# A change to a kernel

A Trainium2 kernel in raw Bass. Each change is traced through the code before it is run; then its result is given, and at the end why.

## The inputs

The reference program's inputs, by name, type and shape:

~~~text
x: float32 [3125, 256]
src: int32 [50000]
dst: int32 [50000]
L0_gnn_weight: float32 [256, 256]
L0_gnn_attn_l: float32 [4, 64]
L0_gnn_attn_r: float32 [4, 64]
L0_ffn_attention_mask: float32 [8, 1, 1, 128]
L0_ffn_wr: float32 [256, 1]
L0_ffn_br: float32 [1]
L0_ffn_w1: float32 [256, 1024]
L0_ffn_b1: float32 [1024]
L0_ffn_w2: float32 [1024, 256]
L0_ffn_b2: float32 [256]
L1_gnn_W: float32 [256, 256]
L1_gnn_b: float32 [256]
L1_ffn_W_fx: float32 [256, 512]
L1_ffn_b_fx: float32 [512]
L1_ffn_W_x: float32 [256, 512]
L1_ffn_b_x: float32 [512]
L1_ffn_W_slice: float32 [64, 64]
L1_ffn_b_slice: float32 [64]
L1_ffn_W_q: float32 [64, 64]
L1_ffn_W_k: float32 [64, 64]
L1_ffn_W_v: float32 [64, 64]
L1_ffn_W_out: float32 [512, 256]
L1_ffn_b_out: float32 [256]
L1_ffn_temperature: float32 [1, 8, 1, 1]
L2_gnn_W: float32 [256, 256]
L2_gnn_b: float32 [256]
L2_ffn_router_w: float32 [8, 256]
L2_ffn_w1: float32 [8, 256, 256]
L2_ffn_b1: float32 [8, 256]
L2_ffn_w2: float32 [8, 256, 256]
L2_ffn_b2: float32 [8, 256]
L3_gnn_W: float32 [256, 8, 32]
L3_gnn_att_src: float32 [8, 32]
L3_gnn_att_dst: float32 [8, 32]
L3_gnn_bias: float32 [256]
L3_ffn_Wr: float32 [256, 8]
L3_ffn_br: float32 [8]
L3_ffn_W1: float32 [8, 256, 512]
L3_ffn_b1: float32 [8, 512]
L3_ffn_W2: float32 [8, 512, 256]
L3_ffn_b2: float32 [8, 256]
L3_ffn_gamma: float32 [256]
L3_ffn_beta: float32 [256]
~~~

## The kernel

This version passes the check below. Parts that the changes do not touch are left out, as marked.

~~~python
import concourse.bass as bass
from concourse import mybir
from contextlib import ExitStack
F32 = mybir.dt.float32
I32 = mybir.dt.int32
BF16 = mybir.dt.bfloat16
ALU = mybir.AluOpType
ACT = mybir.ActivationFunctionType
AX = mybir.AxisListType
ds = bass.ds
P = 128
D = 256
KB = D // P
N_NODES = 3125
N_EDGES = 50000
NT = (N_NODES + P - 1) // P
REST = N_NODES - (NT - 1) * P
CH = 5
NC = NT // CH
CW = CH * P
HALF = CW // 2
ROW = 264
ET = 392
SLOTS = 416
GRP = 8
NG = 4
# ... lines 27 to 29 left out
KSEL = 1561
# ... lines 31 to 34 left out
AHEAD = 5
def tiles_before(st):
    return NT * ORDER.index(st)
def rows_before(st):
    return NT * GNNS.index(st)
class Chain:
    def __init__(self, sem):
        self.sem, self.done, self.turn = sem, 0, 0
    def mark(self, ins):
        ins.then_inc(self.sem, 1)
        self.done += 1
    def sync(self, eng):
        eng.wait_ge(self.sem, self.turn + self.done)
    def step(self, eng, ins):
        self.mark(ins)
        self.sync(eng)
    def enter(self, i, per):
        self.turn, self.first = i * per, self.done
    def leave(self, n, per):
        assert self.done - self.first == per, (self.done - self.first, per)
        self.done, self.turn = self.first + n * per, 0
def build(nc, a, out):
    ctx = ExitStack()
    with ctx:
# ... lines 59 to 61 left out
        def sem(name):
            if name not in sems:
                sems[name] = ctx.enter_context(nc.semaphore(name))
            return sems[name]
        X = sb("X", [P, NT * D])
        ACC = sb("ACC", [P, NT * ROW])
        BIG = sb("BIG", [P, 12800])
        XS = sb("XS", [P, CH * D])
# ... lines 70 to 74 left out
        OH = sb("OH", [P, 2 * GRP * P])
        SRCI = sb("SRCI", [P, SLOTS + GRP * NG], I32)
        DREL = sb("DREL", [P, SLOTS + GRP * NG])
        IDX = sb("IDX", [P, NG * GRP], I32)
        WROW = sb("WROW", [1, 512], I32)
        IDENT = sb("IDENT", [P, P])
        ONES = sb("ONES", [P, P])
# ... lines 82 to 85 left out
        LOWER = sb("LOWER", [P, P])
# ... lines 87 to 93 left out
        T1 = sb("T1", [P, NT])
        T2 = sb("T2", [P, NT])
        DINV = sb("DINV", [P, NT])
        SMALL = sb("SMALL", [P, 6 * 200])
        IDN = sb("IDN", [P, 2 * NT], I32)
        SLI = sb("SLI", [P, 4], I32)
        SLF = sb("SLF", [P, 16])
        TMP = sb("TMP", [P, 2 * ROW])
        COEF = sb("COEF", [P, NT])
        CSTB = sb("CSTB", [P, 13 * D])
        B1 = sb("B1", [P, 16])
        PB = [ctx.enter_context(nc.psum_tensor(f"PB{i}", [P, 512], F32)) for i in range(8)]
        table = nc.dram_tensor("table", (NT * P, ROW), F32, kind="Internal").ap()
        wtab = nc.dram_tensor("wtab", (1, NT * P), F32, kind="Internal").ap()
        G = BIG[:, 0:BODY * ROW]
        RANKROW = BIG[:, 5120:5120 + NT * P]
        JUNK = BIG[:, 5120 + NT * P:5120 + 2 * NT * P]
        HT = BIG[:, 0:8 * CW]
# ... lines 112 to 117 left out
        ob = OH[:, 0:HB * P].bitcast(BF16)
        oa = TMP[:, 0:HB * NT].bitcast(BF16)
# ... lines 120 to 124 left out
        def tile(buf, t, w=D, stride=D):
            return buf[:, ds(t * stride, w)]
# ... lines 127 to 134 left out
        LBIAS = CSTB[:, 9 * D:11 * D]
        SWT = BIG[:, :]
        VW, MO, MM = ACC[0:64, 0:2048], ACC[0:64, 2048:3072], ACC[:, 4096:5120]
        TOKT = XS[:, 0:1024]
        NORM, RN, RNB, KT, VT = SW[0:1, 0:512], SW[0:1, 512:1024], SW[0:64, 512:1024], SW[0:64, 1024:1536], SW[0:64, 1536:2048]
        TOK, QT, ATT, ATTT = XT[0:64, 0:512], XT[0:64, 512:1024], SW[0:64, 0:512], SW[0:64, 2048:2560]
        ROUTER = CSTB[:, 12 * D:12 * D + 16]
        B2D = ACC[0:8 * CH, 0:CH * D]
        COMBW = SMALL[:, 960:960 + P]
        COMB = COMBW[:, 0:8 * CH]
        COMBT = SMALL[0:8 * CH, 800:800 + P]
        AD = SMALL[:, 0:16 * NT]
        OH4, OHT = WA, WB
        WHEAD = sb("WHEAD", [1, 512], I32)
# ... lines 149 to 154 stand in the diff
            sp.dma_start(dst2, a["dst"].rearrange("(p c) -> p c", p=P)).then_inc(sem("ld_dst"), 16)
            sp.wait_ge(sem("x_padded"), 1)
            sp.dma_start(X[:, 0:(NT - 1) * D].rearrange("p (t c) -> p t c", c=D),
                         a["x"][0:(NT - 1) * P, :].rearrange("(t p) c -> p t c", p=P)).then_inc(sem("ld_x"), 16)
            sp.dma_start(X[0:REST, (NT - 1) * D:NT * D], a["x"][(NT - 1) * P:N_NODES, :]).then_inc(sem("ld_x"), 16)
            with nc.allow_non_contiguous_dma(reason="edge index columns"):
                sp.dma_start(IDN[:, 0:NT], a["dst"][0:NT * P].rearrange("(t p) -> p t", p=P)).then_inc(sem("ld_idn"), 16)
# ... lines 162 to 164 left out
            sp.dma_start(CSTB[:, 0:D], a["L0_gnn_attn_l"].rearrange("h d -> (h d)").partition_broadcast(P)).then_inc(sem("ld_w0"), 16)
            sp.dma_start(CSTB[:, D:2 * D], a["L0_gnn_attn_r"].rearrange("h d -> (h d)").partition_broadcast(P)).then_inc(sem("ld_w0"), 16)
            def store_table(st):
                for c in range(NC):
                    sp.wait_ge(sem("rows"), rows_before(st) + AHEAD + (c + 1) * CH)
                    sp.dma_start(table[c * CW:(c + 1) * CW, :].rearrange("(t p) c -> p t c", p=P),
                                 ACC[:, c * CH * ROW:(c + 1) * CH * ROW].rearrange("p (t c) -> p t c", c=ROW)).then_inc(sem("table_stored"), 16)
                    sp.wait_ge(sem("table_stored"), (GNNS.index(st) * NC + c + 1) * 16)
# ... lines 173 to 177 left out
            sp.dma_start(CSTB[:, 2 * D:3 * D], a["L0_ffn_b2"].partition_broadcast(P)).then_inc(sem("ld_f0"), 16)
            sp.dma_start(CSTB[:, 3 * D:4 * D], a["L0_ffn_wr"].rearrange("a b -> (a b)").partition_broadcast(P)).then_inc(sem("ld_f0"), 16)
            sp.dma_start(SLF[:, 15:16], a["L0_ffn_br"].partition_broadcast(P)).then_inc(sem("ld_f0"), 16)
            sp.wait_ge(sem("f0_scoreT"), 1)
            sp.dma_start(wtab.rearrange("a (t p) -> (a t) p", p=P), TMP[0:NT, 0:P]).then_inc(sem("f0_wtab"), 16)
            sp.wait_ge(sem("f0_wtab"), 16)
            sp.dma_start(RANKROW, wtab.rearrange("a b -> (a b)").partition_broadcast(P)).then_inc(sem("f0_rankrow"), 16)
            for n, name in ((4, "L1_gnn_b"), (5, "L2_gnn_b"), (6, "L3_gnn_bias"), (7, "L3_ffn_gamma"), (8, "L3_ffn_beta")):
                sp.dma_start(CSTB[:, n * D:(n + 1) * D], a[name].partition_broadcast(P)).then_inc(sem("ld_bias"), 16)
# ... lines 187 to 217 left out
            sp.dma_start(CSTB[:, 0:D], a["L3_gnn_att_src"].rearrange("h d -> (h d)").partition_broadcast(P)).then_inc(sem("ld_w3"), 16)
            sp.dma_start(CSTB[:, D:2 * D], a["L3_gnn_att_dst"].rearrange("h d -> (h d)").partition_broadcast(P)).then_inc(sem("ld_w3"), 16)
# ... lines 220 to 223 left out
            for k in range(2):
# ... lines 225 to 232 left out
                sp.dma_start(CSTB[:, k * D:(k + 1) * D], one("L3_ffn_b2").rearrange("e c -> (e c)").partition_broadcast(P)).then_inc(sem("ld_f3"), 16)
            sp.wait_ge(sem("finished"), 1)
            sp.dma_start(out[0:(NT - 1) * P, :].rearrange("(t p) c -> p t c", p=P),
                         X[:, 0:(NT - 1) * D].rearrange("p (t c) -> p t c", c=D)).then_inc(sem("stored"), 16)
            sp.dma_start(out[(NT - 1) * P:N_NODES, :], X[0:REST, (NT - 1) * D:NT * D]).then_inc(sem("stored"), 16)
            sp.wait_ge(sem("stored"), 32)
        @block.gpsimd
        def _(g):
# ... lines 241 to 256 left out
            g.wait_ge(sem("table_stored"), 16 * NC)
            g.wait_ge(sem("ld_idn"), 32)
            for t in range(NT):
                g.indirect_dma_start(out=BIG[:, t * ROW:(t + 1) * ROW], out_offset=None, in_=table,
                                     in_offset=bass.IndirectOffsetOnAxis(ap=IDN[:, t:t + 1], axis=0)).then_inc(sem("g0_gathered"), 16)
                g.indirect_dma_start(out=ACC[:, t * ROW:(t + 1) * ROW], out_offset=None, in_=table,
                                     in_offset=bass.IndirectOffsetOnAxis(ap=IDN[:, NT + t:NT + t + 1], axis=0)).then_inc(sem("g0_gathered"), 16)
            def gather_slots(tb, st):
                g.wait_ge(sem("table_stored"), (GNNS.index(tb) + 1) * NC * 16)
# ... lines 266 to 268 left out
                with g.Fori(0, TURNS) as i:
                    for q in range(NG):
                        n = i * BODY + q * GRP
                        r = (q + 2) % NG
                        g.wait_ge(sem(f"{st}_mm"), BODY + n - GRP)
                        g.wait_ge(sem(f"{st}_ix"), i * NG + q + 1)
                        g.tensor_copy(IDX[:, r * GRP:(r + 1) * GRP], SRCI[:, ds(n + 2 * GRP, GRP)]).then_inc(sem(f"{st}_ix"), 1)
                        for k in range(q * GRP, (q + 1) * GRP):
                            g.indirect_dma_start(out=G[:, k * ROW:(k + 1) * ROW], out_offset=None, in_=table,
                                                 in_offset=bass.IndirectOffsetOnAxis(ap=IDX[:, k:k + 1], axis=0)).then_inc(sem(f"{st}_in{q}"), 16)
                g.wait_ge(sem(f"{st}_ix"), TURNS * NG + 2)
# ... lines 280 to 282 left out
            for k in range(GRP):
                g.indirect_dma_start(out=G[:, k * ROW:(k + 1) * ROW], out_offset=None, in_=table,
                                     in_offset=bass.IndirectOffsetOnAxis(ap=IDX[:, k:k + 1], axis=0)).then_inc(sem("a3_in0"), 16)
        @block.tensor
        def _(pe):
# ... lines 288 to 293 left out
            with pe.Fori(0, ET // (2 * HB)) as i:
# ... lines 295 to 302 left out
            pe.matmul(PB[6][:, 0:NT], ONES[:, :], T1[:, :], start=True, stop=True).then_inc(sem("totals"), 1)
# ... lines 304 to 309 left out
            def turn(st, c, j):
                n = c * CH + j
                pe.wait_ge(sem("xs"), tiles_before(st) + n + 1)
                pe.wait_ge(sem("xt"), tiles_before(st) + AHEAD + n + 1 - (1 if j == 0 else 2))
                for b in range(KB):
                    mm = pe.transpose(PB[j % 2][:, b * P:(b + 1) * P], XS[:, j * D + b * P:j * D + (b + 1) * P], IDENT[:, :])
                mm.then_inc(sem("tp"), 1)
            def project(st, width):
                pe.sem_inc(sem(f"{st}_mm"), AHEAD)
                with pe.Fori(0, NC) as c:
                    for j in range(CH):
                        turn(st, c, j)
                    for j in range(CH):
                        n = c * CH + j
                        pe.wait_ge(sem("xt"), tiles_before(st) + AHEAD + n + 1)
                        pe.wait_ge(sem("rows"), rows_before(st) + AHEAD + n + 1 - CH)
                        for b in range(KB):
                            mm = pe.matmul(PB[2 + j][:, 0:width], XT[:, b * CW + j * P:b * CW + (j + 1) * P],
                                           WG[:, b * GW:b * GW + width], start=(b == 0), stop=(b == KB - 1))
                        mm.then_inc(sem(f"{st}_mm"), 1)
            pe.wait_ge(sem("g0_weights"), 1)
# ... lines 331 to 339 stand in the diff
                        pe.wait_ge(sem(f"{st}_act"), AHEAD + n + 1 - 2)
                        for s in range(2):
                            for b in range(KB):
# ... lines 343 to 348 stand in the diff
                        pe.wait_ge(sem(f"{st}_out"), AHEAD + n + 1 - (1 if j == 0 else 2))
                        for h in range(8):
# ... lines 351 to 356 stand in the diff
            pe.wait_ge(sem("f0_scoreT"), 1)
            ffn("f0", WA, WB)
            def sum_slots(st, width):
                pe.sem_inc(sem(f"{st}_mm"), BODY)
                with pe.Fori(0, TURNS) as i:
                    for q in range(NG):
                        pe.wait_ge(sem(f"{st}_in{q}"), 16 * GRP * (i + 1))
                        pe.wait_ge(sem(f"{st}_oh"), i * NG + q + 1)
                        for k in range(GRP):
                            n = i * BODY + q * GRP + k
                            pe.wait_ge(sem(f"{st}_acc"), BODY + n + 1 - GRP)
                            pe.matmul(PB[k][:, 0:width], OH[:, ((q % 2) * GRP + k) * P:((q % 2) * GRP + k + 1) * P],
                                      G[:, (q * GRP + k) * ROW:(q * GRP + k) * ROW + width], start=True, stop=True).then_inc(sem(f"{st}_mm"), 1)
# ... lines 370 to 372 left out
            def slices(st):
# ... lines 374 to 385 left out
                for k in (4, 5):
                    pe.matmul(PB[k][:, :], ONES[:, :], TMP[:, 0:512], start=True, stop=False, skip_group_check=True)
                pe.matmul(PB[6][0:1, :], ONES[:, 0:1], TMP[:, 0:512], start=True, stop=False, skip_group_check=True)
                with pe.Fori(0, NC) as c:
                    for j in range(CH):
                        turn(st, c, j)
                    for j in range(CH):
                        n = c * CH + j
                        pe.wait_ge(sem("xt"), tiles_before(st) + AHEAD + n + 1)
# ... lines 395 to 399 left out
                    for j in range(CH):
# ... lines 401 to 403 left out
                        for b in range(KB):
                            pe.matmul(PB[4 + b][:, :], XS[:, j * D + b * P:j * D + (b + 1) * P], w, start=False, stop=False, skip_group_check=True)
# ... lines 406 to 410 left out
                for k in (4, 5):
                    pe.matmul(PB[k][:, :], ONES[:, :], TMP[:, 0:512], start=False, stop=True, skip_group_check=True)
                pe.matmul(PB[6][0:1, :], ONES[:, 0:1], TMP[:, 0:512], start=False, stop=True, skip_group_check=True).then_inc(sem(f"{st}_sums"), 1)
                pe.wait_ge(sem(f"{st}_norm"), 1)
                for h in range(8):
                    o = slice(h * 64, h * 64 + 64)
# ... lines 417 to 425 left out
                for h in range(8):
                    o = slice(h * 64, h * 64 + 64)
# ... lines 428 to 445 left out
                with pe.Fori(0, NC) as c:
# ... lines 447 to 455 left out
                    for j in range(CH):
                        n = c * CH + j
                        pe.wait_ge(sem(f"{st}_out"), AHEAD + n + 1 - (1 if j == 0 else 2))
# ... lines 459 to 465 left out
            def experts(st):
                pe.sem_inc(sem(f"{st}_hid"), AHEAD)
                with pe.Fori(0, NC) as c:
                    pe.wait_ge(sem(f"{st}_b2"), AHEAD + c)
                    for j in range(CH):
                        turn(st, c, j)
                    pe.wait_ge(sem("xt"), tiles_before(st) + AHEAD + c * CH + CH)
# ... lines 473 to 477 left out
                    def hidden(e):
                        for h in range(KB):
# ... lines 480 to 484 left out
                            mm.then_inc(sem(f"{st}_hid"), 1)
                    def outputs(e):
                        pe.wait_ge(sem(f"{st}_act"), AHEAD + (c * 8 + e) * 2 + 2)
                        for j in range(CH):
                            pe.wait_ge(sem(f"{st}_out"), AHEAD + (c * 8 + e) * CH + j + 1 - 2)
# ... lines 490 to 507 left out
            def sum_attended(st):
                regs = [pe.alloc_register(f"{st}_win{k}") for k in range(GRP)]
                def turned(g, r, first):
                    pe.wait_ge(sem(f"{st}_oh"), g + 1)
                    for s in range(2):
                        if not first:
                            pe.wait_ge(sem(f"{st}_tpc"), 2 * g + s - 1)
                        for k in range(4):
                            o = (r * GRP + s * 4 + k) * P
                            mm = pe.transpose(PB[4 + s][:, k * P:(k + 1) * P], OH4[:, o:o + P], IDENT[:, :])
                        mm.then_inc(sem(f"{st}_turned"), 1)
                def terms(g, r, n0):
                    pe.wait_ge(sem(f"{st}_tpc"), 2 * g + 2)
                    pe.wait_ge(sem(f"{st}_z"), g)
                    pe.load(regs, WHEAD[0:1, ds(n0, GRP)] if not isinstance(n0, int) else WHEAD[0:1, n0:n0 + GRP])
                    for k in range(GRP):
                        w = pe.snap(regs[k], min_val=0, max_val=(NT - 1) * 8)
                        mm = pe.matmul(PB[6 + r % 2][:, k * 16:k * 16 + 16].rearrange("p (a h) -> p a h", a=2), OHT[:, ((r % 2) * GRP + k) * P:((r % 2) * GRP + k + 1) * P],
                                       AD.rearrange("p (a n) -> p a n", a=2)[:, :, ds(w, 8)], start=True, stop=True)
                    mm.then_inc(sem(f"{st}_ad"), 1)
                pe.sem_inc(sem(f"{st}_mm"), BODY)
                turned(0, 0, True)
                pe.wait_ge(sem("g3_ad"), 1)
                turned(1, 1, False)
                terms(0, 0, 0)
# ... lines 533 to 542 stand in the diff
                                      G[:, (q * GRP + k) * ROW:(q * GRP + k + 1) * ROW], start=True, stop=True).then_inc(sem(f"{st}_mm"), 1)
            pe.wait_ge(sem("g3_weights"), 1)
            project("g3", 272)
            pe.wait_ge(sem("g3_umax"), 1)
            pe.transpose(PB[0][0:8, 0:P], SMALL[:, 800:808], IDENT[:, :]).then_inc(sem("g3_uT"), 1)
            pe.wait_ge(sem("g3_udiag"), 1)
            pe.matmul(PB[0][:, 0:8], ONES[0:8, :], SMALL[0:8, 816:824], start=True, stop=True).then_inc(sem("g3_u"), 1)
            sum_attended("a3")
            pe.wait_ge(sem("f3_stats"), 1)
            for b in range(KB):
                for t in range(NT):
                    pe.matmul(PB[b][:, 0:1], X[:, t * D + b * P:t * D + (b + 1) * P], RSTD[:, t:t + 1], start=(t == 0), stop=False)
# ... lines 555 to 558 left out
            for b in range(KB):
                mm = pe.matmul(PB[2][:, 0:8], OH[:, b * P:(b + 1) * P], WR[:, b * 8:b * 8 + 8], start=(b == 0), stop=(b == KB - 1))
# ... lines 561 to 564 left out
        def _(act):
# ... lines 566 to 568 left out
            def ln_root(st):
                act.wait_ge(sem("var"), ORDER.index(st) + 1)
                act.activation(T1[:, :], VAR[:, :], ACT.Sqrt).then_inc(sem("std"), 1)
            def to_xt(st, c, j):
                act.wait_ge(sem("tp"), tiles_before(st) + AHEAD + c * CH + j + 1)
                act.activation(XT[:, :].rearrange("p (b n) -> p b n", b=KB)[:, :, j * P:(j + 1) * P],
                               PB[j % 2][:, 0:D].rearrange("p (b n) -> p b n", b=KB), ACT.Copy).then_inc(sem("xt"), 1)
            def project(st):
                with act.Fori(0, NC) as c:
                    for j in range(CH):
                        act.wait_ge(sem(f"{st}_mm"), AHEAD + c * CH + j + 1 - CH)
# ... lines 580 to 595 stand in the diff
            act.activation(ADS[:, 0:4 * NT], ADS[:, 0:4 * NT], ACT.Exp).then_inc(sem("g0_exp"), 1)
            ln_root("f0")
            act.wait_ge(sem("f0_scoreP"), 1)
            act.activation(TMP[0:NT, 0:P], PB[2][0:NT, 0:P], ACT.Copy).then_inc(sem("f0_scoreT"), 1)
            ffn("f0", ACT.Gelu_apprx_tanh)
            ln_root("g1")
            project("g1")
            def slices(st):
                act.sem_inc(sem(f"{st}_swt"), AHEAD)
                with act.Fori(0, NC) as c:
                    for j in range(CH):
                        act.wait_ge(sem(f"{st}_lg"), AHEAD + c * CH + j + 1 - CH)
                        to_xt(st, c, j)
                    for j in range(CH):
# ... lines 610 to 612 left out
                        act.activation(w, w, ACT.Exp).then_inc(sem(f"{st}_exp"), 1)
# ... lines 614 to 617 left out
                act.activation(ATT, ATT, ACT.Exp, scale=0.125).then_inc(sem(f"{st}_exp2"), 1)
                act.sem_inc(sem(f"{st}_ob"), AHEAD)
                with act.Fori(0, NC) as c:
# ... lines 621 to 626 left out
            def to_swt(st, n):
                act.wait_ge(sem(f"{st}_tok"), AHEAD + n + 1)
                act.activation(SWT.rearrange("p (b n) -> p b n", b=4)[:, :, ds(n * P, P)], PB[7][:, :].rearrange("p (b n) -> p b n", b=4),
# ... lines 630 to 637 left out
            with act.Fori(0, NC) as c:
                act.wait_ge(sem(f"{st}_hid"), AHEAD + c * 16)
                for j in range(CH):
                    to_xt(st, c, j)
                act.wait_ge(sem(f"{st}_sub"), c + 1)
                act.activation(COMB, COMB, ACT.Exp).then_inc(sem(f"{st}_exp"), 1)
                for h in range(16):
                    act.wait_ge(sem(f"{st}_hid"), AHEAD + c * 16 + h + 1)
                    for s in range(2):
                        ins = act.activation(HT[:, (h % 4) * CW + s * HALF:(h % 4) * CW + (s + 1) * HALF], PB[2 + 2 * (h % 2) + s][:, 0:HALF],
                                             ACT.Gelu, bias=B1[:, h:h + 1])
                    ins.then_inc(sem(f"{st}_act"), 1)
# ... lines 650 to 657 left out
            def exps(g, r):
                act.wait_ge(sem(f"{st}_z"), g + 2)
                act.activation(G[:, r * GRP * ROW:(r + 1) * GRP * ROW].rearrange("p (k c) -> p k c", c=ROW)[:, :, D:D + 8],
                               TMP[:, (r % 2) * 64:(r % 2 + 1) * 64].rearrange("p (k h) -> p k h", k=GRP), ACT.Exp).then_inc(sem(f"{st}_exp"), 1)
# ... lines 662 to 664 left out
            with act.Fori(0, TURNS) as i:
                for q in range(NG):
# ... lines 667 to 678 left out
            act.activation(T1[:, :], VAR[:, :], ACT.Sqrt).then_inc(sem("std"), 1)
        @block.vector
        def _(v):
            line = dvec
            v.sem_inc(sem("rows"), AHEAD)
            v.memset(X[:, (NT - 1) * D:NT * D], 0.0).then_inc(sem("x_padded"), 1)
# ... lines 685 to 694 left out
            with v.Fori(0, ET // (2 * HB)) as i:
                for r in range(2):
# ... lines 697 to 700 left out
                    v.tensor_tensor(oa[:, r * HB * NT:(r + 1) * HB * NT].rearrange("p (k n) -> p k n", k=HB),
                                    IOTAB[:, 0:NT].unsqueeze(1).to_broadcast([P, HB, NT]),
                                    dhib[:, ds(i * 2 * HB + r * HB, HB)].unsqueeze(2).to_broadcast([P, HB, NT]),
                                    ALU.is_equal).then_inc(sem("h_onehot"), 1)
            v.wait_ge(sem("hist"), 1)
            v.tensor_copy(T1[:, :], PB[7][:, 0:NT]).then_inc(sem("hist_sb"), 1)
# ... lines 707 to 728 left out
            for k in range(4):
                ins = v.tensor_scalar(slot_dstf[:, k * P:(k + 1) * P], slot_dstf[:, k * P:(k + 1) * P], SLF[:, k:k + 1], None, ALU.subtract)
            ins.then_inc(sem("slot_rows"), 1)
# ... lines 732 to 738 left out
            def ln_stats(st):
                with v.Fori(0, NT) as t:
                    v.bn_stats(tile(ST6, t, 6, 6), tile(X, t)).then_inc(sem("bn"), 1)
                moments(st)
            def moments(st):
                v.wait_ge(sem("bn"), tiles_before(st) + NT)
# ... lines 745 to 752 left out
                v.scalar_tensor_tensor(VAR[:, :], T2[:, :], 1.0 / D, T1[:, :], ALU.mult, ALU.add).then_inc(sem("var"), 1)
                v.wait_ge(sem("std"), ORDER.index(st) + 1)
                line.step(v, v.reciprocal(RSTD[:, :], T1[:, :]))
# ... lines 756 to 758 left out
            def ln_apply(st, c, j, keep):
                t = c * CH + j
                v.wait_ge(sem("tp"), tiles_before(st) + AHEAD + t + 1 - CH)
                v.tensor_scalar(XS[:, j * D:(j + 1) * D], tile(X, t), MEAN[:, ds(t, 1)], RSTD[:, ds(t, 1)],
                                ALU.subtract, ALU.mult).then_inc(sem("xs"), 1)
                if keep:
                    line.mark(v.tensor_scalar(tile(X, t), tile(X, t), ONEP[:, ds(t, 1)], NMR[:, ds(t, 1)], ALU.mult, ALU.add))
            def attention_columns(dst, left, right, w, done):
                for b in range(KB):
                    for k, vec in ((0, left), (1, right)):
                        line.step(v, v.tensor_tensor(TMP[:, 0:D], WG[:, b * GW:b * GW + D], vec, ALU.mult))
                        line.step(v, v.tensor_reduce(dst(b, k), TMP[:, 0:D].rearrange("p (h d) -> p h d", h=w), AX.X, ALU.add))
# ... lines 771 to 776 left out
            attention_columns(lambda b, k: WG[:, b * GW + D + 4 * k:b * GW + D + 4 * k + 4], CSTB[:, 0:D], CSTB[:, D:2 * D], 4, "g0_weights")
            def project(st, width, scaled):
                with v.Fori(0, NC) as c:
                    for j in range(CH):
                        ln_apply(st, c, j, False)
                    for j in range(CH):
                        t = c * CH + j
                        v.wait_ge(sem(f"{st}_mm"), AHEAD + t + 1)
                        if scaled:
                            ins = v.tensor_scalar(tile(ACC, t, width, ROW), PB[2 + j][:, 0:width], DINV[:, ds(t, 1)], None, ALU.mult)
                        else:
                            ins = v.tensor_copy(tile(ACC, t, min(width, ROW), ROW), PB[2 + j][:, 0:min(width, ROW)])
                            if width > ROW:
                                ins = v.tensor_copy(AD[:, ds(t * 8, 8)], PB[2 + j][:, ROW:width])
                        ins.then_inc(sem("rows"), 1)
            project("g0", ROW, False)
            v.wait_ge(sem("g0_gathered"), 16 * 2 * NT)
            heads = lambda buf: buf.rearrange("p (t c) -> p t c", c=ROW)
            al = ADS[:, 0:4 * NT].rearrange("p (t h) -> p t h", h=4)
            z2 = SMALL[:, 200:200 + 4 * NT].rearrange("p (t h) -> p t h", h=4)
            line.step(v, v.tensor_tensor(al, heads(ACC[:, :])[:, :, D:D + 4], heads(BIG[:, 0:NT * ROW])[:, :, D + 4:D + 8], ALU.add))
            line.step(v, v.tensor_scalar(z2, al, 0.01, None, ALU.mult))
            line.step(v, v.tensor_tensor(al, al, z2, ALU.max))
            line.step(v, v.tensor_reduce(T1[:, :], al, AX.X, ALU.max))
            v.tensor_tensor(al, al, T1[:, :].unsqueeze(2).to_broadcast([P, NT, 4]), ALU.subtract).then_inc(sem("g0_logit"), 1)
            v.wait_ge(sem("g0_exp"), 1)
            line.step(v, v.tensor_reduce(T1[:, :], al, AX.X, ALU.add))
            line.step(v, v.reciprocal(T2[:, :], T1[:, :]))
            line.step(v, v.tensor_tensor(T2[:, :], T2[:, :], MASK[:, :], ALU.mult))
            line.step(v, v.tensor_tensor(al, al, T2[:, :].unsqueeze(2).to_broadcast([P, NT, 4]), ALU.mult))
            per = 3
            with v.Fori(0, NT) as t:
                line.enter(t, per)
                line.step(v, v.tensor_tensor(TMP[:, 0:D].rearrange("p (h d) -> p h d", h=4), tile(BIG, t, D, ROW).rearrange("p (h d) -> p h d", h=4),
                                             ADS[:, ds(t * 4, 4)].unsqueeze(2).to_broadcast([P, 4, 64]), ALU.mult))
                line.step(v, v.tensor_reduce(TMP[:, D:D + 64], TMP[:, 0:D].rearrange("p (h d) -> p d h", h=4), AX.X, ALU.add))
                line.mark(v.tensor_tensor(tile(X, t).rearrange("p (h d) -> p h d", h=4), tile(X, t).rearrange("p (h d) -> p h d", h=4),
                                          TMP[:, D:D + 64].unsqueeze(1).to_broadcast([P, 4, 64]), ALU.add))
            line.leave(NT, per)
            line.sync(v)
            ln_stats("f0")
            v.wait_ge(sem("ld_f0"), 16 * 6)
            per = 2
            with v.Fori(0, NT) as t:
                line.enter(t, per)
                line.step(v, v.tensor_scalar(TMP[:, 0:D], tile(X, t), MEAN[:, ds(t, 1)], RSTD[:, ds(t, 1)], ALU.subtract, ALU.mult))
                line.step(v, v.scalar_tensor_tensor(TMP[:, D:2 * D], TMP[:, 0:D], 1.0, CSTB[:, 3 * D:4 * D], ALU.mult, ALU.mult, accum_out=T1[:, ds(t, 1)]))
            line.leave(NT, per)
            line.sync(v)
# ... lines 826 to 859 stand in the diff
                    v.tensor_tensor(OH[:, half * GRP * P:(half + 1) * GRP * P].rearrange("p (k n) -> p k n", k=GRP),
                                    IOTA[:, :].unsqueeze(1).to_broadcast([P, GRP, P]),
                                    DREL[:, ds(first, GRP)].unsqueeze(2).to_broadcast([P, GRP, P]), ALU.is_equal).then_inc(sem(f"{st}_oh"), 1)
                onehot(0, 0)
                regs = [v.alloc_register(f"{st}_row{k}") for k in range(GRP)]
                with v.Fori(0, TURNS) as i:
                    for q in range(NG):
# ... lines 867 to 869 left out
                        v.load(regs, WROW[0:1, ds(n0, GRP)])
                        for k in range(GRP):
                            row = v.snap(regs[k], min_val=0, max_val=(NT - 1) * ROW)
                            v.wait_ge(sem(f"{st}_mm"), BODY + n0 + k + 1)
                            v.wait_ge(sem(f"{st}_acc"), BODY + n0 + k)
                            dst = ACC[:, ds(row, width)]
# ... lines 876 to 879 left out
            def gcn(st, sums, bias):
                ln_stats(st)
                project(st, D, True)
                v.wait_ge(sem("table_stored"), (GNNS.index(st) + 1) * NC * 16)
                v.wait_ge(sem("rows"), rows_before(st) + AHEAD + NT)
                sum_slots(sums, D)
                per = 2
                v.wait_ge(sem("ld_bias"), 16 * 5)
                with v.Fori(0, NT) as t:
                    line.enter(t, per)
                    line.step(v, v.scalar_tensor_tensor(TMP[:, 0:D], tile(ACC, t, D, ROW), DINV[:, ds(t, 1)], bias, ALU.mult, ALU.add))
                    line.step(v, v.scalar_tensor_tensor(tile(X, t), TMP[:, 0:D], 0.0, tile(X, t), ALU.max, ALU.add))
                line.leave(NT, per)
                line.sync(v)
            gcn("g1", "a1", CSTB[:, 4 * D:5 * D])
# ... lines 895 to 897 left out
            line.mark(v.tensor_copy(BXR.rearrange("p (h n) -> p h n", h=8), BX.unsqueeze(2).to_broadcast([64, 8, P])))
            line.mark(v.memset(TMP[:, 0:512], 0.0))
# ... lines 900 to 905 left out
            line.mark(v.tensor_tensor(g8(WXS[:, 0:512]), g8(PB[0][:, :]), rt, ALU.mult))
            line.mark(v.tensor_tensor(g8(WXS[:, 512:1024]), g8(PB[1][:, :]), rt, ALU.mult))
# ... lines 908 to 911 left out
            per = 3 * CH
            with v.Fori(0, NC) as c:
                line.enter(c, per)
                for j in range(CH):
                    v.wait_ge(sem(f"{st}_tok"), AHEAD + c * CH + j + 1 - CH)
                    ln_apply(st, c, j, False)
                def shift(j):
# ... lines 919 to 923 left out
                    line.step(v, v.tensor_reduce(SMALL[:, j * 8:j * 8 + 8], g8(w), AX.X, ALU.max))
                    v.tensor_tensor(g8(w), g8(w), SMALL[:, j * 8:j * 8 + 8].unsqueeze(2).to_broadcast([P, 8, 64]), ALU.subtract).then_inc(sem(f"{st}_sub"), 1)
                def normalise(j):
# ... lines 927 to 929 left out
                    v.wait_ge(sem(f"{st}_exp"), n + 1)
                    line.step(v, v.tensor_reduce(sm, g8(w), AX.X, ALU.add))
                    line.step(v, v.reciprocal(sm, sm))
                    v.tensor_scalar(sm, sm, MASK[:, ds(n, 1)], None, ALU.mult).then_inc(sem(f"{st}_rs"), 1)
# ... lines 934 to 969 left out
            for k in range(4):
                line.mark(v.tensor_copy(MM[0:64, k * D:(k + 1) * D], PB[k][0:64, 0:D]))
                ins = v.tensor_copy(MO[:, k * D:(k + 1) * D], PB[k][0:64, D:2 * D])
            ins.then_inc(sem(f"{st}_mout"), 1)
            v.sem_inc(sem(f"{st}_out"), AHEAD)
            with v.Fori(0, NC) as c:
                for j in range(CH):
                    n = c * CH + j
                    v.wait_ge(sem(f"{st}_y"), AHEAD + n + 1)
                    v.tensor_tensor(tile(X, n), tile(X, n), PB[4 + j % 2][:, 0:D], ALU.add).then_inc(sem(f"{st}_out"), 1)
            v.wait_ge(sem(f"{st}_out"), AHEAD + NT)
# ... lines 981 to 993 left out
            v.memset(ACC[:, 0:CH * D], 0.0).then_inc(sem(f"{st}_b2zero"), 1)
            ln_stats(st)
            v.wait_ge(sem("ld_m2"), 16 * 9)
            v.sem_inc(sem(f"{st}_out"), AHEAD)
# ... lines 998 to 1003 left out
            per = CH + 22
            with v.Fori(0, NC) as c:
# ... lines 1006 to 1009 left out
                line.step(v, v.tensor_reduce(BEST, r8(PB[1][:, 0:8 * CH]), AX.X, ALU.max))
                v.tensor_tensor(r8(COMB), r8(PB[1][:, 0:8 * CH]), wide(BEST), ALU.subtract).then_inc(sem(f"{st}_sub"), 1)
                v.wait_ge(sem(f"{st}_exp"), c + 1)
                line.step(v, v.tensor_reduce(TOT, r8(COMB), AX.X, ALU.add))
# ... lines 1014 to 1025 left out
                for e in range(8):
                    for j in range(CH):
                        n = (c * 8 + e) * CH + j
                        v.wait_ge(sem(f"{st}_y"), n + 1)
                        v.wait_ge(sem(f"{st}_out"), AHEAD + n + 1 - CH)
                        v.scalar_tensor_tensor(tile(X, c * CH + j), PB[6 + (e * CH + j) % 2][:, 0:D], COMB[:, j * 8 + e:j * 8 + e + 1], tile(X, c * CH + j),
                                               ALU.mult, ALU.add).then_inc(sem(f"{st}_out"), 1)
# ... lines 1033 to 1035 left out
                v.wait_ge(sem(f"{st}_out"), AHEAD + (c + 1) * 8 * CH)
                for k in range(3):
                    w = min(512, CH * D - k * 512)
                    xx = X[:, ds(c * CH * D + k * 512, w)]
                    ins = v.tensor_tensor(xx, xx, PB[k][:, 0:w], ALU.add)
                ins.then_inc(sem(f"{st}_b2"), 1)
                v.wait_ge(sem(f"{st}_b2"), AHEAD + c + 1)
            line.leave(NC, per)
# ... lines 1044 to 1048 left out
            attention_columns(lambda b, k: WG[:, b * GW + D + 8 * k:b * GW + D + 8 * k + 8], CSTB[:, 0:D], CSTB[:, D:2 * D], 8, "g3_weights")
# ... lines 1050 to 1052 left out
            line.step(v, v.tensor_reduce(UM, ACC[:, :].rearrange("p (t c) -> p c t", c=ROW)[:, D:D + 8, :], AX.X, ALU.max))
            v.sem_inc(sem(f"{st}_umax"), 1)
            v.wait_ge(sem(f"{st}_uT"), 1)
            line.step(v, v.tensor_reduce(SMALL[0:8, 808:809], PB[0][0:8, 0:P], AX.X, ALU.max))
# ... lines 1057 to 1064 left out
            v.wait_ge(sem("table_stored"), (GNNS.index(st) + 1) * NC * 16)
            line.step(v, v.memset(ACC[:, :], 0.0))
# ... lines 1067 to 1069 left out
            def onehot(r, first):
                v.tensor_tensor(OH4[:, r * GRP * P:(r + 1) * GRP * P].rearrange("p (k n) -> p k n", k=GRP),
                                IOTA[:, :].unsqueeze(1).to_broadcast([P, GRP, P]),
                                DREL[:, ds(first, GRP)].unsqueeze(2).to_broadcast([P, GRP, P]), ALU.is_equal).then_inc(sem(f"{st}_oh"), 1)
            def logits(g, r, gathered):
                v.wait_ge(sem(f"{st}_in{r}"), gathered)
                v.wait_ge(sem(f"{st}_ad"), g + 1)
                rows = G[:, r * GRP * ROW:(r + 1) * GRP * ROW].rearrange("p (k c) -> p k c", c=ROW)
                terms = PB[6 + r % 2][:, 0:16 * GRP].rearrange("p (k c) -> p k c", c=16)
                z, low = r8(TMP[:, (r % 2) * 64:(r % 2 + 1) * 64]), r8(TMP[:, 128:192])
                line.step(v, v.tensor_tensor(z, rows[:, :, D:D + 8], terms[:, :, 0:8], ALU.add))
# ... lines 1081 to 1097 stand in the diff
                line.enter(i, per * NG)
                for q in range(NG):
                    g = i * NG + q
# ... lines 1101 to 1111 stand in the diff
                        dst = ACC[:, ds(row, ROW)]
                        v.tensor_tensor(dst, dst, PB[k % 4][:, 0:ROW], ALU.add).then_inc(sem(f"{st}_acc"), 1)
            line.leave(TURNS, per * NG)
            v.wait_ge(sem(f"{st}_acc"), BODY + SLOTS)
            for r in regs:
                v.free_register(r)
            DEN = SMALL[:, 400:400 + 8 * NT]
            line.step(v, v.tensor_scalar(h8(DEN), ACC[:, :].rearrange("p (t c) -> p t c", c=ROW)[:, :, D:D + 8], 1e-16, None, ALU.add))
            line.step(v, v.reciprocal(DEN, DEN))
            per = 3
            with v.Fori(0, NT) as t:
                line.enter(t, per)
                line.step(v, v.tensor_tensor(TMP[:, 0:D].rearrange("p (h d) -> p h d", h=8), tile(ACC, t, D, ROW).rearrange("p (h d) -> p h d", h=8),
                                             DEN[:, ds(t * 8, 8)].unsqueeze(2).to_broadcast([P, 8, 32]), ALU.mult))
                line.step(v, v.tensor_tensor(TMP[:, 0:D], TMP[:, 0:D], CSTB[:, 6 * D:7 * D], ALU.add))
                line.step(v, v.scalar_tensor_tensor(tile(X, t), TMP[:, 0:D], 0.0, tile(X, t), ALU.max, ALU.add))
            line.leave(NT, per)
# ... lines 1129 to 1131 left out
            v.tensor_reduce(SMALL[:, 0:1], NMR[:, :], AX.X, ALU.add).then_inc(sem(f"{st}_stats"), 1)
            v.wait_ge(sem(f"{st}_mean"), 1)
            for b in range(KB):
                ins = v.tensor_scalar(OH[:, b * P:(b + 1) * P], ONES[:, :], PB[b][:, 0:1], 1.0 / N_NODES, ALU.mult, ALU.mult)
            ins.then_inc(sem(f"{st}_meanb"), 1)
# ... lines 1137 to 1139 left out
            def softmax8(n):
                line.step(v, v.tensor_reduce(S1, R, AX.X, ALU.max))
                v.tensor_scalar(R, R, S1, None, ALU.subtract).then_inc(sem(f"{st}_sub"), 1)
                v.wait_ge(sem(f"{st}_exp"), n)
                line.step(v, v.tensor_reduce(S1, R, AX.X, ALU.add))
# ... lines 1145 to 1148 left out
            line.step(v, v.tensor_scalar(P2, R, float(N_NODES), None, ALU.mult))
# ... lines 1150 to 1157 left out
            for k, F in ((0, F1), (1, F2)):
                line.step(v, v.tensor_tensor(W8, F, IOTA[:, 0:8], ALU.mult))
                line.step(v, v.tensor_reduce(SMALL[:, 42 + k:43 + k], W8, AX.X, ALU.add))
            v.tensor_copy(CHOSEN[:, :], SMALL[0:1, 42:44]).then_inc(sem(f"{st}_chosen"), 1)
            v.tensor_scalar(SMALL[:, 48:49], B2_, B1_, None, ALU.subtract).then_inc(sem(f"{st}_sub"), 1)
            v.wait_ge(sem(f"{st}_exp"), 3)
            line.step(v, v.tensor_scalar(SMALL[:, 49:50], SMALL[:, 48:49], 1.0, None, ALU.add))
            line.step(v, v.reciprocal(SMALL[:, 50:51], SMALL[:, 49:50]))
            line.step(v, v.tensor_tensor(SMALL[:, 51:52], SMALL[:, 48:49], SMALL[:, 50:51], ALU.mult))
            v.wait_ge(sem("ld_f3"), 16 * 8)
            for k in range(2):
                w = WB[:, k * 1024:(k + 1) * 1024]
                line.mark(v.tensor_scalar(w, w, SMALL[:, 50 + k:51 + k], None, ALU.mult))
            line.step(v, v.tensor_scalar(CSTB[:, 0:D], CSTB[:, 0:D], SMALL[:, 50:51], None, ALU.mult))
# ... lines 1172 to 1193 stand in the diff
                line.enter(t, per)
                o = tile(ACC, t, D, ROW)
                line.step(v, v.tensor_scalar(TMP[:, 0:D], o, MEAN[:, ds(t, 1)], RSTD[:, ds(t, 1)], ALU.subtract, ALU.mult))
                line.step(v, v.tensor_tensor(TMP[:, 0:D], TMP[:, 0:D], CSTB[:, 7 * D:8 * D], ALU.mult))
                line.step(v, v.tensor_tensor(TMP[:, 0:D], TMP[:, 0:D], CSTB[:, 8 * D:9 * D], ALU.add))
                line.step(v, v.tensor_tensor(tile(X, t), tile(X, t), TMP[:, 0:D], ALU.add))
            line.leave(NT, per)
# ... lines 1201 to 1223 left out
~~~

## The check

Each version is built for the chip and then run in the instruction-level simulator with its race detector on. The run must end, and the outputs must be finite and agree with the reference within bounds. A version can fail by a data race, a semaphore race, a deadlock, NaN or inf, wrong values, a read of memory that it has not written, or a refusal by the build. The simulator fills memory that was never written with NaN and refuses most reads of bytes that still belong to an earlier tile.

## Change 1, to the kernel above

~~~diff
--- before.py
+++ after.py
@@ -149,6 +149,10 @@
         WR, BR = CSTB[:, 12 * D + 16:12 * D + 32], CSTB[:, 12 * D + 32:12 * D + 40]
         CHOSEN = sb("CHOSEN", [1, 2], I32)
         dvec = Chain(sem("dve_line"))
+        def chunks(eng, body):
+            with eng.Fori(0, NC - 1) as c:
+                body(c, True)
+            body(NC - 1, False)
         block = ctx.enter_context(nc.Block())
         @block.sync
         def _(sp):
@@ -331,9 +335,7 @@
             project("g0", ROW)
             def ffn(st, w1, w2):
                 pe.sem_inc(sem(f"{st}_hid"), AHEAD)
-                with pe.Fori(0, NC) as c:
-                    for j in range(CH):
-                        turn(st, c, j)
+                def body(c, more):
                     pe.wait_ge(sem("xt"), tiles_before(st) + AHEAD + c * CH + CH)
                     for h in range(8):
                         n = c * 8 + h
@@ -343,6 +345,9 @@
                                 mm = pe.matmul(PB[2 + 2 * (h % 2) + s][:, 0:HALF], w1[:, b * 1024 + h * P:b * 1024 + (h + 1) * P],
                                                XT[:, b * CW + s * HALF:b * CW + (s + 1) * HALF], start=(b == 0), stop=(b == KB - 1))
                         mm.then_inc(sem(f"{st}_hid"), 1)
+                    if more:
+                        for j in range(CH):
+                            turn(st, c + 1, j)
                     pe.wait_ge(sem(f"{st}_act"), AHEAD + c * 8 + 8)
                     for j in range(CH):
                         n = c * CH + j
@@ -351,6 +356,9 @@
                             mm = pe.matmul(PB[6 + j % 2][:, 0:D], HT[:, h * CW + j * P:h * CW + (j + 1) * P], w2[:, h * D:(h + 1) * D],
                                            start=(h == 0), stop=(h == 7))
                         mm.then_inc(sem(f"{st}_y"), 1)
+                for j in range(CH):
+                    turn(st, 0, j)
+                chunks(pe, body)
             pe.wait_ge(sem("f0_score"), 1)
             pe.transpose(PB[2][0:NT, 0:P], COEF[:, :], IDENT[:, :]).then_inc(sem("f0_scoreP"), 1)
             pe.wait_ge(sem("ld_f0"), 16 * 6)
@@ -533,10 +541,11 @@
                 with pe.Fori(0, TURNS) as i:
                     for q in range(NG):
                         g = i * NG + q
-                        turned(g + 2, (q + 2) % NG, False)
                         terms(g + 1, q + 1, (g + 1) * GRP)
                         pe.wait_ge(sem(f"{st}_scaled"), g + 1)
                         for k in range(GRP):
+                            if k == 4:
+                                turned(g + 2, (q + 2) % NG, False)
                             n = i * BODY + q * GRP + k
                             pe.wait_ge(sem(f"{st}_acc"), BODY + n + 1 - 4)
                             pe.matmul(PB[k % 4][:, 0:ROW], OH4[:, (q * GRP + k) * P:(q * GRP + k + 1) * P],
@@ -580,16 +589,19 @@
                         to_xt(st, c, j)
             def ffn(st, func):
                 act.sem_inc(sem(f"{st}_act"), AHEAD)
-                with act.Fori(0, NC) as c:
-                    act.wait_ge(sem(f"{st}_hid"), AHEAD + c * 8)
-                    for j in range(CH):
-                        to_xt(st, c, j)
+                def body(c, more):
                     for h in range(8):
                         act.wait_ge(sem(f"{st}_hid"), AHEAD + c * 8 + h + 1)
                         k = 2 + 2 * (h % 2)
                         for s in range(2):
                             ins = act.activation(HT[:, h * CW + s * HALF:h * CW + (s + 1) * HALF], PB[k + s][:, 0:HALF], func, bias=B1[:, h:h + 1])
                         ins.then_inc(sem(f"{st}_act"), 1)
+                    if more:
+                        for j in range(CH):
+                            to_xt(st, c + 1, j)
+                for j in range(CH):
+                    to_xt(st, 0, j)
+                chunks(act, body)
             ln_root("g0")
             project("g0")
             act.wait_ge(sem("g0_logit"), 1)
@@ -826,34 +838,39 @@
             line.mark(v.tensor_scalar(T2[:, :], MASK[:, :], BIG_NUM, -BIG_NUM, ALU.mult, ALU.add))
             line.step(v, v.tensor_scalar(T1[:, :], T1[:, :], SLF[:, 15:16], None, ALU.add))
             v.tensor_tensor(COEF[:, :], T1[:, :], T2[:, :], ALU.add).then_inc(sem("f0_score"), 1)
-            v.wait_ge(sem("f0_rankrow"), 16)
             SC = SMALL[:, 400:400 + 3 * NT]
             line.step(v, v.memset(SC, 0.0))
-            for t in range(NT):
-                line.step(v, v.tensor_scalar(JUNK[:, t * P:NT * P], RANKROW[:, t * P:NT * P], COEF[:, t:t + 1], 0.0, ALU.is_gt, ALU.add, accum_out=SC[:, t:t + 1]))
-                if t:
-                    line.step(v, v.tensor_scalar(JUNK[:, 0:t * P], RANKROW[:, 0:t * P], COEF[:, t:t + 1], 0.0, ALU.is_ge, ALU.add, accum_out=SC[:, NT + t:NT + t + 1]))
-                line.step(v, v.scalar_tensor_tensor(OH[:, 0:P], RANKROW[:, t * P:(t + 1) * P], COEF[:, t:t + 1], LOWER[:, :], ALU.is_equal, ALU.mult,
-                                                 accum_out=SC[:, 2 * NT + t:2 * NT + t + 1]))
-            line.sync(v)
-            line.step(v, v.tensor_tensor(T1[:, :], SC[:, 0:NT], SC[:, NT:2 * NT], ALU.add))
-            line.step(v, v.tensor_tensor(T1[:, :], T1[:, :], SC[:, 2 * NT:3 * NT], ALU.add))
-            line.step(v, v.tensor_scalar(T1[:, :], T1[:, :], float(KSEL), None, ALU.is_lt))
-            line.step(v, v.tensor_tensor(COEF[:, :], T1[:, :], COEF[:, :], ALU.mult))
+            NODE_SCORE = SMALL[:, 500:500 + NT]
+            line.step(v, v.tensor_copy(NODE_SCORE, COEF[:, :]))
+            def coefficients(c):
+                for t in range(c * CH, (c + 1) * CH):
+                    score = NODE_SCORE[:, t:t + 1]
+                    line.mark(v.tensor_scalar(JUNK[:, t * P:NT * P], RANKROW[:, t * P:NT * P], score, 0.0, ALU.is_gt, ALU.add, accum_out=SC[:, t:t + 1]))
+                    if t:
+                        line.mark(v.tensor_scalar(JUNK[:, 0:t * P], RANKROW[:, 0:t * P], score, 0.0, ALU.is_ge, ALU.add, accum_out=SC[:, NT + t:NT + t + 1]))
+                    line.step(v, v.scalar_tensor_tensor(OH[:, 0:P], RANKROW[:, t * P:(t + 1) * P], score, LOWER[:, :], ALU.is_equal, ALU.mult,
+                                                        accum_out=SC[:, 2 * NT + t:2 * NT + t + 1]))
+                cs = slice(c * CH, (c + 1) * CH)
+                line.step(v, v.tensor_tensor(T1[:, cs], SC[:, 0:NT][:, cs], SC[:, NT:2 * NT][:, cs], ALU.add))
+                line.step(v, v.tensor_tensor(T1[:, cs], T1[:, cs], SC[:, 2 * NT:3 * NT][:, cs], ALU.add))
+                line.step(v, v.tensor_scalar(T1[:, cs], T1[:, cs], float(KSEL), None, ALU.is_lt))
+                line.step(v, v.tensor_tensor(COEF[:, cs], T1[:, cs], NODE_SCORE[:, cs], ALU.mult))
             v.sem_inc(sem("f0_out"), AHEAD)
-            per = 2 * CH
-            with v.Fori(0, NC) as c:
-                line.enter(c, per)
-                for j in range(CH):
-                    ln_apply("f0", c, j, True)
+            for j in range(CH):
+                ln_apply("f0", 0, j, True)
+            for c in range(NC):
+                if c + 1 < NC:
+                    for j in range(CH):
+                        ln_apply("f0", c + 1, j, True)
+                if c == 0:
+                    v.wait_ge(sem("f0_rankrow"), 16)
+                coefficients(c)
                 for j in range(CH):
                     t = c * CH + j
                     v.wait_ge(sem("f0_y"), t + 1)
                     v.tensor_tensor(TMP[:, (j % 2) * D:(j % 2 + 1) * D], PB[6 + j % 2][:, 0:D], CSTB[:, 2 * D:3 * D], ALU.add).then_inc(sem("f0_out"), 1)
                     v.wait_ge(sem("f0_out"), AHEAD + t + 1)
-                    line.mark(v.scalar_tensor_tensor(tile(X, t), TMP[:, (j % 2) * D:(j % 2 + 1) * D], COEF[:, ds(t, 1)], tile(X, t), ALU.mult, ALU.add))
-            line.leave(NC, per)
-            line.sync(v)
+                    line.step(v, v.scalar_tensor_tensor(tile(X, t), TMP[:, (j % 2) * D:(j % 2 + 1) * D], COEF[:, t:t + 1], tile(X, t), ALU.mult, ALU.add))
             def sum_slots(st, width):
                 v.sem_inc(sem(f"{st}_acc"), BODY)
                 def onehot(half, first):
@@ -1081,17 +1098,19 @@
                 line.step(v, v.tensor_scalar(low, z, 0.2, None, ALU.mult))
                 line.step(v, v.tensor_tensor(z, z, low, ALU.max))
                 v.tensor_tensor(z, z, terms[:, :, 8:16], ALU.subtract).then_inc(sem(f"{st}_z"), 1)
-            def scale(g, r):
-                v.wait_ge(sem(f"{st}_exp"), g + 1)
-                for k in range(GRP):
+            def scale(g, r, first, count):
+                if first == 0:
+                    v.wait_ge(sem(f"{st}_exp"), g + 1)
+                for k in range(first, first + count):
                     row = G[:, (r * GRP + k) * ROW:(r * GRP + k + 1) * ROW]
                     chans = row[:, 0:D].rearrange("p (h d) -> p h d", h=8)
                     ins = v.tensor_tensor(chans, chans, row[:, D:D + 8].unsqueeze(2).to_broadcast([P, 8, 32]), ALU.mult)
-                ins.then_inc(sem(f"{st}_scaled"), 1)
+                if first + count == GRP:
+                    ins.then_inc(sem(f"{st}_scaled"), 1)
             for r in range(3):
                 onehot(r, r * GRP)
             logits(0, 0, 16 * GRP)
-            scale(0, 0)
+            scale(0, 0, 0, GRP)
             regs = [v.alloc_register(f"{st}_row{k}") for k in range(GRP)]
             per = 3
             with v.Fori(0, TURNS) as i:
@@ -1101,11 +1120,12 @@
                     n0 = i * BODY + q * GRP
                     v.wait_ge(sem(f"{st}_mm"), BODY + n0)
                     onehot((q + 3) % NG, n0 + 3 * GRP)
-                    logits(g + 1, (q + 1) % NG, 16 * GRP * (i + 1 + (q + 1) // NG))
                     v.load(regs, WROW[0:1, ds(n0, GRP)])
                     for k in range(GRP):
-                        if k == 4:
-                            scale(g + 1, (q + 1) % NG)
+                        if k == 2:
+                            logits(g + 1, (q + 1) % NG, 16 * GRP * (i + 1 + (q + 1) // NG))
+                        elif k > 3:
+                            scale(g + 1, (q + 1) % NG, (k - 4) * 2, 2)
                         row = v.snap(regs[k], min_val=0, max_val=(NT - 1) * ROW)
                         v.wait_ge(sem(f"{st}_mm"), BODY + n0 + k + 1)
                         v.wait_ge(sem(f"{st}_acc"), BODY + n0 + k)
@@ -1172,22 +1192,29 @@
             v.scalar_tensor_tensor(CSTB[:, 0:D], CSTB[:, D:2 * D], SMALL[:, 51:52], CSTB[:, 0:D], ALU.mult, ALU.add).then_inc(sem(f"{st}_weights"), 1)
             v.wait_ge(sem(f"{st}_weights"), 1)
             v.sem_inc(sem(f"{st}_out"), AHEAD)
+            for j in range(CH):
+                ln_apply(st, 0, j, False)
             per = CH
-            with v.Fori(0, NC) as c:
-                line.enter(c, per)
+            def body(c, more):
+                v.wait_ge(sem("xs"), tiles_before(st) + c * CH + CH)
                 for j in range(CH):
-                    ln_apply(st, c, j, False)
+                    line.mark(v.tensor_tensor(tile(ACC, c * CH + j, D, ROW), XS[:, j * D:(j + 1) * D], CSTB[:, 0:D], ALU.add))
+                line.sync(v)
+                if more:
+                    for j in range(CH):
+                        ln_apply(st, c + 1, j, False)
                 for j in range(CH):
                     t = c * CH + j
                     o = tile(ACC, t, D, ROW)
                     v.wait_ge(sem(f"{st}_y"), t + 1)
-                    v.wait_ge(sem("xs"), tiles_before(st) + t + 1)
-                    v.tensor_tensor(TMP[:, 0:D], PB[6 + j % 2][:, 0:D], XS[:, j * D:(j + 1) * D], ALU.add).then_inc(sem(f"{st}_out"), 1)
+                    v.tensor_tensor(o, PB[6 + j % 2][:, 0:D], o, ALU.add).then_inc(sem(f"{st}_out"), 1)
                     v.wait_ge(sem(f"{st}_out"), AHEAD + t + 1)
-                    line.step(v, v.tensor_tensor(o, TMP[:, 0:D], CSTB[:, 0:D], ALU.add))
                     v.bn_stats(tile(ST6, t, 6, 6), o).then_inc(sem("bn"), 1)
-            line.leave(NC, per)
-            line.sync(v)
+            with v.Fori(0, NC - 1) as c:
+                line.enter(c, per)
+                body(c, True)
+            line.leave(NC - 1, per)
+            body(NC - 1, False)
             moments("n3")
             per = 4
             with v.Fori(0, NT) as t:
~~~

### Trace

1. Hunks in order.
 - A: new `chunks(eng, body)`, a Fori over NC-1 = 4 trips, then `body(4, False)`.
 - B, C: PE `ffn`: `turn` for chunk 0 is hoisted and `turn(c+1)` sits between hidden and output matmuls (XS, PB[0..1], XT, PB[2..5], PB[6..7]; `tp`, `xt`, `xs`, `hid`, `act`, `y`).
 - D: a3 on PE: `turned(g+2)` moves from the group's start to k == 4 (OH4, PB[4..5]).
 - E: ACT `ffn`: `to_xt(c+1)` follows the eight activations; the wait `hid >= AHEAD + c*8` is gone.
 - F: DVE f0: scores go to NODE_SCORE = SMALL[:, 500:525]; ranking is done per chunk inside a Python loop; ln_apply runs one chunk ahead.
 - G, H: DVE a3: `scale` is split over k = 4..7, `logits` moves to k == 2, after `v.load`.
 - I: DVE f3: ACC is first XS+CSTB, then PB is added in place; ln_apply runs one chunk ahead.

2. Hunks B/E, XT. Can `to_xt(c+1)` overwrite XT under hidden matmuls? ACT at h = 7 waits `hid >= AHEAD + c*8 + 8`, so all hidden matmuls of chunk c are complete first. For c = 0 the removed wait was on AHEAD alone; `to_xt(0)` still waits `tp`, raised by a transpose, and the skill page on TensorE says MATMULs complete in program order, so older XT reads are over. PE's next hidden matmuls wait `xt >= tiles + AHEAD + c*CH + CH`.

3. PB[0..1]. For c+1 = 1: n = 5, j = 0 waits `xt >= T+AHEAD+5` (all chunk 0 copied); j = 1 waits T+AHEAD+5; j = 2 waits +6, meaning tile 5 has left PB[0]. ACT produces that after h = 7, whose hid increment PE has already issued. No circle there.

4. HT. ACT's h = 0 of chunk 1 writes HT[0] while PE may still read chunk 0? ACT waits `hid >= AHEAD+9`; PE issues that matmul after outputs of chunk 0, and completion is in order. PB[2..5] are held by `act >= AHEAD+n-1`; for n = 8 that is AHEAD+7, already passed through the wait for AHEAD+8. Ordered.

5. XS and liveness in f0. DVE: ln_apply chunk 0 waits `tp` up to T+AHEAD+0; chunk 1 waits T+AHEAD+1..5, supplied by PE's hoisted `turn(0)`. PE's `turn(1)` needs `xs` T+6..10, given before DVE waits `f0_y`. Middle trip c = 2: DVE has seen y of chunk 1 (10), writes chunk 3 after tp of chunk 2, which PE issued in body 1 before outputs(1). Last trip: no look-ahead on any of the three engines, `more` False against `c + 1 < NC`. Counts agree at 25.

6. Start of f0. PE needs `f0_scoreT` and `ld_f0`; both follow `f0_score`, which precedes DVE's ln_apply. SP's rankrow needs only scoreT and wtab. DVE blocking on rankrow at c = 0 blocks nobody that rankrow needs.

7. The moved rankrow wait. It used to order COEF's write before later reads on DVE. Now `tensor_copy(NODE_SCORE, COEF)` comes earlier. Is COEF complete? Between them is `line.step(v, v.memset(SC, 0.0))`, which waits for the memset's completion. DVE is strict FIFO, and the Trainium skill's page on VectorE says a semaphore or an intervening DVE op removes the stale read; here both are present. The memset's wait covers the earlier COEF write.
   COEF overwritten while PE transposes it? `coefficients(0)` follows rankrow, which follows scoreT, which follows the transpose. TMP, read by the wtab DMA, is first rewritten after the same wait.

8. BIG. HT is columns 0..5119, RANKROW 5120..8319, JUNK 8320..11519, inside 12800. The ranking now runs beside ACT's HT writes, with no overlap. NODE_SCORE 500..524 misses SC 400..474 and z2 200..299; it fits SMALL's 1200. Aliases in lines 112 to 117 and 120 to 124 are not printed.

9. Ranking values. For t: columns t*P up use is_gt, 0..t*P use is_ge, the diagonal uses LOWER. The two JUNK writes are disjoint; the third op's step syncs all marks. SC[NT+0] stays 0 from the memset. Slices of 5 columns give the same COEF. T1 is not touched by ACT here: its next Sqrt waits `var` of g1. Each COEF column is written with a step before its use. X's `keep` write is marked and covered by the syncs in `coefficients`; the final update is a step, so dropping `line.sync` leaves nothing open.

10. Outputs f0: PE at j = 0 waits out AHEAD+n, else AHEAD+n-1; DVE gives them tile by tile. TMP halves alternate, each update now synced.

11. Hunk D. Group g = 0: terms(1) waits tpc >= 4, z >= 1; scaled >= 1; matmuls k = 0..3 need acc >= BODY-3..BODY, already there. Then turned(2): oh >= 3 (three onehots before the loop), tpc >= 3 and >= 4. Nothing in it needs DVE's k >= 4. OH4 slot 2 is next rewritten by DVE in group 3 after mm of group 2. terms(2) in group 1 needs tpc >= 6, whose transposes came at k == 4 of group 0. The ACT copy code (lines 667 to 678) is left out; whichever of copy and exps comes first, the copy needs `turned` (reachable with group g-1's acc) and exps needs z from k == 2, so neither order closes a circle through printed lines.

12. Hunk H. DVE group g: mm >= BODY+n0, onehot(g+3), load, k = 0, 1 added; k == 2 logits(g+1) waits `ad >= g+2`, from terms(g+1), issued at the start of PE group g. Is that term blocked? It needs z >= g+1, for g > 0 from logits(g-1). PB[6+(g+1)%2] was last read by logits(g-1), which z covers. The gather for group g+1 waits on mm up to group g-1 in the printed form. k = 4 waits exp >= g+2; k = 4..7 scale rows 0-1, 2-3, 4-5, 6-7; `scaled` rises once at first+count == 8. PE's next group waits scaled >= g+2. The line count is 3 steps per q, 12 per trip = `per * NG`. The registers are loaded once, before the k loop; logits does not touch them. Last trip: gathered count is i+2 for q = 3, served by the trailing 8 gathers.

13. TMP in a3: half r%2 was last read by exps of group g-1, which scale(g-1) awaited. Column block 128..191 is DVE only.

14. Hunk I. c = 0: xs >= T+5, then 5 marks, sync; `per = CH` = 5 matches leave's assertion with NC-1 = 4, giving first+20, then body(4) adds 5 with turn 0. XS of chunk 1 is written after that sync and after tp of chunk 0. PE `turn(1)` gets its xs before DVE waits y. `tensor_tensor(o, PB, o)` has one PSUM input and one SBUF input, legal; o was synced. bn_stats follows the wait on out, and `moments` waits `bn` T+25. The sum is reassociated only. CSTB was waited for by `f3_weights`. TMP is no longer used.

15. Weighing. The riskiest new access is the early NODE_SCORE copy of COEF, closed by the memset's `line.step`; next is XT reuse, closed by ACT's wait on the eighth `hid`, and the a3 handshake, whose counts all stay reachable. What remains is in unprinted ACT lines and aliases. No fault was found on printed lines; the forecast is a pass.

Verdict before the run: it passes the check (chance of passing: 85 in 100).

### Result

The version passed the check.

## Why change 1 passed

A near version deadlocked:

~~~text
DeadlockException: Deadlock detected!
simulate(): machine quiescent with 7 timeline(s) still parked — deadlock:
  Core 0: PE waits for DVE, DVE waits for PE.
  The program has branches, so an instruction said to be still to come may never run.
  Core 0: PE is stuck at I-3405 (RegisterAlu, just before kernel.py:319): xs (Sem164) is 180 and must be >= 181. DVE I-8348 (TensorScalarPtr, kernel.py:774) would add 1, but comes 4 instructions after I-8337, where DVE is stuck; 4 more instructions would add to it.
[cut]
~~~

From that version to this one:

~~~diff
--- before.py
+++ after.py
@@ -1197,13 +1197,17 @@
             per = CH
             def body(c, more):
+                v.wait_ge(sem("xs"), tiles_before(st) + c * CH + CH)
+                for j in range(CH):
+                    line.mark(v.tensor_tensor(tile(ACC, c * CH + j, D, ROW), XS[:, j * D:(j + 1) * D], CSTB[:, 0:D], ALU.add))
+                line.sync(v)
+                if more:
+                    for j in range(CH):
+                        ln_apply(st, c + 1, j, False)
                 for j in range(CH):
                     t = c * CH + j
                     o = tile(ACC, t, D, ROW)
                     v.wait_ge(sem(f"{st}_y"), t + 1)
-                    v.tensor_tensor(TMP[:, 0:D], PB[6 + j % 2][:, 0:D], XS[:, j * D:(j + 1) * D], ALU.add).then_inc(sem(f"{st}_out"), 1)
+                    v.tensor_tensor(o, PB[6 + j % 2][:, 0:D], o, ALU.add).then_inc(sem(f"{st}_out"), 1)
                     v.wait_ge(sem(f"{st}_out"), AHEAD + t + 1)
-                    if more:
-                        ln_apply(st, c + 1, j, False)
-                    line.step(v, v.tensor_tensor(o, TMP[:, 0:D], CSTB[:, 0:D], ALU.add))
                     v.bn_stats(tile(ST6, t, 6, 6), o).then_inc(sem("bn"), 1)
             with v.Fori(0, NC - 1) as c:
~~~

The place most easily broken is the look-ahead between DVE and PE in the f3 loop. PE's `body(c, more)` issues all five `turn(st, c + 1, j)` before its output matmuls, and each turn waits for `xs` of the next chunk. DVE must therefore write that whole chunk before it first waits for `f3_y`. Here it does: `ln_apply(st, c + 1, j, False)` runs for all j after `line.sync(v)` and above `v.wait_ge(sem(f"{st}_y"), t + 1)`.

The near version called `ln_apply` inside the output loop, below that wait. Its message fits: PE waits for `xs` >= 181 at 180. With 175 as the stage base (7 × 25, inferred, since ORDER is not printed), 180 is chunk 0 done and 181 is the first tile of chunk 1. DVE I-8348 would add it but stands behind I-8337, likely the wait for `f3_y` >= 1, which only PE's later outputs raise.

The early write of XS is safe on DVE's side because XS plus the bias is first written into ACC and synced, so no later line in the loop needs the old XS; the wait on `tp` in `ln_apply` holds it behind PE's transposes of the old tile. The rule, that a wait holds back every later instruction of its queue, is shown by the code and the message. PE's f3 call is not printed; the stop in `turn` agrees with `ffn`.

On a chip. No chip run of this version is shown, and a pass in the simulator leaves that open.

The trace in hindsight. The forecast was right. Step 14 decided it: "PE `turn(1)` gets its xs before DVE waits y", with the sync on ACC before XS is overwritten. Step 5 shows the same order for f0.

Step 6 is false in "both follow `f0_score`": SP issues the `ld_f0` loads before its own wait on `f0_scoreT`, and DVE waits for `ld_f0` before forming the score. No circle follows.

Step 14 is false in "`moments` waits `bn` T+25": T there is the f3 base, but `moments("n3")` waits for the n3 base plus 25.

Steps 8 and 11 rested on left-out aliases and ACT lines; the pass settles them for the checker only. Step 15 named the COEF copy as riskiest, while the near failure lay in step 14's order.

To carry over. When one engine's loop is changed to issue the next chunk's work ahead of its current outputs, check that the producer raises every semaphore for that next chunk before its own first wait on those outputs, and that the reused buffer's old data has been read by then.
